# A change to a kernel

A Trainium2 kernel in raw Bass. Each change is traced through the code before it is run; then its result is given, and at the end why.

## The inputs

From the reference program:

~~~python
kernel_name = 'mk_lm_tower_d1_tok_ids768_r4_fb9ed2'
~~~

The reference program's inputs, by name, type and shape:

~~~text
x: int32 [32, 128]
mask_BS_i1_0: int32 [32, 128]
fside_BSS_graph: float32 [32, 128, 128]
L0_tok_tok_emb: float32 [30522, 192]
L0_tok_seg_emb: float32 [2, 192]
L0_tok_pos_emb: float32 [128, 192]
L0_tok_dense_w: float32 [192, 192]
L0_tok_dense_b: float32 [192]
L0_tok_ln_gamma: float32 [192]
L0_tok_ln_beta: float32 [192]
L0_attn_Wq: float32 [192, 768]
L0_attn_bq: float32 [768]
L0_attn_Wk: float32 [192, 768]
L0_attn_bk: float32 [768]
L0_attn_Wv: float32 [192, 768]
L0_attn_bv: float32 [768]
L0_attn_Wo: float32 [768, 192]
L0_attn_bo: float32 [192]
L0_ffn_Wr: float32 [8, 192]
L0_ffn_Wi: float32 [8, 768, 192]
L0_ffn_bi: float32 [8, 768]
L0_ffn_Wo: float32 [8, 192, 768]
L0_ffn_bo: float32 [8, 192]
~~~

## The kernel

This version passes the check below. Parts that the changes do not touch are left out, as marked.

~~~python
import concourse.bass as bass
from concourse import mybir
from contextlib import ExitStack
f32 = mybir.dt.float32
f32r = mybir.dt.float32r
bf16 = mybir.dt.bfloat16
i32 = mybir.dt.int32
u32 = mybir.dt.uint32
ALU = mybir.AluOpType
ACT = mybir.ActivationFunctionType
AX = mybir.AxisListType
P = 128
B, S, D = 32, 128, 192
DC = D // 2
NH, HD = 12, 64
A = NH * HD
HALF = 32
BAND = 2 * HALF + 1
G = 4
NG = B // G
SLOT = HALF + S
PITCH = NH * SLOT
HEAD_PAIRS = ((0, 4), (4, 6))
NE, F = 8, 768
FC = F // P
T = B * S
REGION = T + P
ROW = D + 2
NOWHERE = NE * REGION
TILES = (2 * T + NE * (P - 1)) // P
NO_TOKEN = 2 * T
CONSTANTS = 23
KC = 5
def wait_apart(eng, passed, sem, value):
    if not isinstance(value, int):
        value = eng.to_reg(value)
        eng.wait_ge(passed, 1)
    if not isinstance(value, int) or value > 0:
        eng.wait_ge(sem, value)
def exists(m):
    return not isinstance(m, int) or 0 <= m < B
def wait_count(eng, sem, value):
    if not isinstance(value, int) or value > 0:
        eng.wait_ge(sem, value)
def attention_block(nc, dram, route):
    x_ids, mask, graphT = dram["ids"], dram["mask"], dram["graphT"]
    out, shear, rows = dram["out"], dram["shear"], dram["rows"]
    ctx = ExitStack()
    with ctx:
        def sb(name, shape, dt=f32):
            return ctx.enter_context(nc.sbuf_tensor(name, shape, dt))
        def sem(name):
# ... lines 53 to 66 stand in the diff
        ident = sb("ident", [P, P])
        before = sb("before", [P, P], bf16)
        ones_bf = sb("ones_bf", [P, P], bf16)
        expert_i = sb("expert_i", [P, NE], i32)
        token_i = sb("token_i", [P, B], i32)
        expert_no = sb("expert_no", [P, NE])
        token_no = sb("token_no", [P, B])
        minus_half = sb("minus_half", [P, 1])
        ids = sb("ids", [P, B + G], i32)
        seg_i = sb("seg_i", [P, B + G], i32)
        seg_f = sb("seg_f", [P, B + G])
        ids4 = sb("ids4", [P, G], i32)
# ... lines 79 to 89 stand in the diff
        h_ve = sb("h_ve", [P, 1])
        h_rstd = sb("h_rstd", [P, 1])
        hn = sb("hn", [P, D])
# ... lines 93 to 100 left out
        h_res = sb("h_res", [P, B, D])
        xT = sb("xT", [P, 4, G * S], f32r)
        qT = sb("qT", [P, A // P, G * S])
        kT = sb("kT", [P, A // P, G * S])
        v = sb("v", [P, G, A])
        score = [sb(f"score{k}", [P, NH, S]) for k in range(2)]
        prob = [sb(f"prob{k}", [P, NH, S]) for k in range(2)]
# ... lines 108 to 114 left out
        probT = sb("probT", [P, NH, S])
        oT = sb("oT", [P, A // P, S])
# ... lines 117 to 140 left out
        ps_probT = [ctx.enter_context(nc.psum_tensor(f"ps_probT{i}", [P, 512], f32)) for i in range(2)]
        ps_o = ctx.enter_context(nc.psum_tensor("ps_o", [P, 1024], f32))
        ps_a = ctx.enter_context(nc.psum_tensor("ps_a", [P, 512], f32))
        ps_x = ctx.enter_context(nc.psum_tensor("ps_x", [P, 512], f32))
        ps_score = ps_s[:].rearrange("p (o i s) -> p o i s", o=2, s=S)
        ps_qk = [ps_s[:, 0:512], ps_s[:, 512:1024]]
        ps_oT = ps_o[:, 0:A].rearrange("p (c s) -> p c s", s=S)
        ps_attn = ps_o[:, A:A + D]
        ps_logits = ps_x[:, 0:NE]
        ps_rank = ps_x[:, 16:16 + NE]
        ps_total = ps_x[:, 32:32 + NE]
        ps_agg = ps_a[0:DC, 0:2 * S].rearrange("p (c s) -> p c s", s=S)
# ... lines 153 to 158 stand in the diff
        pad_zero = sem("pad_zero")
        setup_pool = sem("setup_pool")
        setup_dve = sem("setup_dve")
        w_hi = sem("w_hi")
        w_lo = sem("w_lo")
# ... lines 164 to 169 stand in the diff
        proj_mm = sem("proj_mm")
        h0_done = sem("h0_done")
        h0_rstd = sem("h0_rstd")
# ... lines 173 to 205 left out
        x2T_ev = sem("x2T_ev")
        logit_mm = sem("logit_mm")
        choice = sem("choice")
# ... lines 209 to 214 left out
        rowa_free = [sem(f"rowa_free{k}") for k in range(2)]
        rowb_free = [sem(f"rowb_free{k}") for k in range(2)]
        block = ctx.enter_context(nc.Block())
        def bcast(row):
            return bass.AP(row.tensor, row.offset, [[0, P]] + list(row.ap))
        def all_heads(stat, w=BAND):
            return stat[:].unsqueeze(2).broadcast_to([P, NH, w])
        @block.sync
# ... lines 223 to 237 stand in the diff
            sp.dma_start(w_router[:], dram["router"].rearrange("(c p) e -> p c e", p=DC)).then_inc(const_in, 16)
            sp.dma_start(w_o[:], dram["wo"].rearrange("(c p) e -> p c e", p=P)).then_inc(const_in, 16)
            sp.wait_ge(setup_pool, 1)
# ... lines 241 to 245 left out
            def store_h2(m, k):
                wait_apart(sp, setup_pool, h2_done, 3 * m + 1)
                sp.dma_start(out[bass.ds(m * S, S), :], h2[k % 2][:]).then_inc(out_free[k % 2], 16)
            def shift(c, k):
                wait_apart(sp, setup_pool, score_ev, 2 * c + 2)
                sp.dma_start(shear[0:P * PITCH].rearrange("(n h m) -> n h m", h=NH, m=SLOT)[:, :, HALF:SLOT],
                             score[k % 2][:]).then_inc(shear_out, 16)
                wait_apart(sp, setup_pool, shear_out, 16 * c + 16)
                wait_apart(sp, setup_pool, probT_mm, 3 * c - 3)
                sp.dma_start(prob[k % 2][:, :, 0:BAND],
                             bass.AP(shear.tensor, 0, [[PITCH + 1, P], [SLOT, NH], [1, BAND]])).then_inc(band_in, 16)
            def group(g):
                n = 4 * g
                if exists(n + 4):
                    for k in range(G):
                        wait_apart(sp, setup_pool, agg_mm, n + k + 1)
                        load_graph(n + 4 + k, k)
                for k in range(G):
# ... lines 264 to 266 left out
                    if exists(c - 1):
                        wait_apart(sp, setup_pool, band_in, 16 * c)
# ... lines 269 to 278 left out
        def _(pool):
            setup = [0]
            def made(ins):
                setup[0] += 1
                ins.then_inc(setup_pool, 1)
                pool.wait_ge(setup_pool, setup[0])
            made(pool.memset(prob[0][:], 0.0))
            made(pool.memset(ids[:, B:B + G], 0))
            pool.wait_ge(ids_in, 32)
            pool.tensor_copy(ids4[:], ids[:, 0:G]).then_inc(staged, 1)
            pool.wait_ge(staged, 1)
            def gather(k):
                pool.indirect_dma_start(tok[k][:], None, dram["tok_emb"],
# ... lines 292 to 294 left out
            made(pool.memset(seg_i[:, B:B + G], 0))
            made(pool.tensor_copy(seg_f[:], seg_i[:]))
            pool.tensor_copy(seg4[:], seg_f[:, 0:G]).then_inc(staged, 1)
            made(pool.memset(minus_half[:], -0.5))
            made(pool.memset(ident[:], 0.0))
            made(pool.affine_select(out=ident[:], in_=ident[:], compare_op=ALU.not_equal, fill=1.0, base=0,
# ... lines 301 to 307 left out
            made(pool.iota(token_i[:], pattern=[[S, B]], base=0, channel_multiplier=1))
            made(pool.tensor_copy(token_no[:], token_i[:]))
            made(pool.tensor_scalar(route[:], expert_no[:], float(REGION), None, ALU.mult))
            made(pool.memset(ones_bf[:], 1.0))
# ... lines 312 to 334 stand in the diff
                wait_apart(pool, setup_pool, done, 2 * n + 1)
                pool.tensor_tensor(out_[:], ve[:], minus_half[:], ALU.pow).then_inc(done, 1)
            def rstd0(a):
                rstd(h0_done, 3 * a + 3, h_mv, h_ve, h_rstd, 1e-12, h0_rstd, a)
            def affine(a, k):
                wait_apart(pool, setup_pool, hn_done, a + 1)
                pool.tensor_tensor(hg[:], hn[:], gamma[:], ALU.mult).then_inc(h1_done, 1)
                wait_apart(pool, setup_pool, h1_done, 2 * a + 1)
                pool.tensor_tensor(h1[k % 2][:], hg[:], beta[:], ALU.add).then_inc(h1_done, 1)
            def keep(a, k):
                wait_apart(pool, setup_pool, h1_done, 2 * a + 2)
                pool.tensor_tensor(h_res[:, bass.ds(a, 1), :].rearrange("p o d -> p (o d)"), h1[k % 2][:],
                                   attn_bo[:], ALU.add).then_inc(kept, 1)
            def rstd1_(a):
                rstd(h1_stat, 2 * a + 2, mv1, ve1, rstd1, 1e-5, h1_rstd, a)
            def low_part(a, k):
                wait_apart(pool, setup_pool, x_done, 3 * a + 3)
# ... lines 352 to 357 stand in the diff
                pool.tensor_copy(ids4[:], ids[:, bass.ds(4 * g + 8, G)]).then_inc(staged, 1)
                wait_apart(pool, setup_pool, staged, 2 * g + 5)
            def subtract_max(n, k):
                wait_apart(pool, setup_pool, max_done, 2 * n + 2)
# ... lines 362 to 365 left out
            def scatter(n, k):
                wait_apart(pool, setup_pool, placed, 9 * n + 9)
                pool.tensor_copy(row_a[k % 2][:, D + 1:D + 2], token_no[:, bass.ds(n, 1)]).then_inc(row_done, 1)
                wait_apart(pool, setup_pool, rowb_x, n + 1)
                pool.tensor_copy(row_b[k % 2][:, D + 1:D + 2], token_no[:, bass.ds(n, 1)]).then_inc(row_done, 1)
                wait_apart(pool, setup_pool, row_done, 2 * n + 2)
# ... lines 372 to 386 stand in the diff
                gather(k)
            def group(g):
                n = 4 * g
# ... lines 390 to 393 left out
                for k in range(G):
# ... lines 395 to 397 left out
                    if more and k == 0:
                        embed(a, 0)
                    if more and k:
                        low_part(a + (0, 0, 1, 3)[k], (0, 0, 1, 3)[k])
                    if more and k == 2:
                        affine(a + 2, 2)
                    if exists(c - 4):
                        scatter(c - 4, k)
                    if more and k < 2:
                        embed(a + k + 1, k + 1)
                        rstd0(a + k)
                        affine(a + k, k)
                    if more and k == 2:
                        rstd1_(a + 2)
                        rstd0(a + 3)
# ... lines 413 to 417 left out
                    if more and k == 1:
# ... lines 419 to 421 left out
                        embed(a + 3, 3)
                    if more and k == 2:
                        affine(a + 3, 3)
                        keep(a + 2, 2)
                        low_part(a + 2, 2)
                        rstd1_(a + 3)
                        keep(a + 3, 3)
# ... lines 429 to 439 left out
            for k in range(2):
                pool.wait_ge(rowa_free[k], 16 * (B // 2 + 1))
                pool.wait_ge(rowb_free[k], 16 * (B // 2 + 1))
        @block.scalar
        def _(act):
            for m, raw in (("q", qT), ("k", kT), ("v", v)):
                w, flat = dram["w" + m], raw[:].rearrange("p a b -> p (a b)")
                act.dma_start(flat[:, 0:A], w[0:P]).then_inc(w_in[m], 16)
                act.dma_start(flat[0:64, A:2 * A], w[P:D]).then_inc(w_in[m], 16)
                act.dma_start(flat[64:P, A:2 * A], w[0:64]).then_inc(w_in[m], 16)
# ... lines 450 to 460 stand in the diff
                               ACT.Copy).then_inc(xt_ev, 1)
            def high(m, raw):
                act.wait_ge(w_in[m], 16 * 6)
                act.activation(w_split[m][:, 0:3, :].rearrange("p c n -> p (c n)"),
                               raw[:].rearrange("p a b -> p (a b)")[:, 0:3 * A], ACT.Copy).then_inc(w_hi, 1)
                i = "qkv".index(m)
                for p in (64, 96):
                    act.activation(bias_hi[p:p + 1, i, :], bias_row[m][p:p + 1, :], ACT.Copy).then_inc(w_hi, 1)
            def qk(g, t):
                act.wait_ge(qk_mm[0], 6 * g + t + 1)
                j = 2 * t
                dst = (qT if j < 6 else kT)[:, j % 6, :]
                act.activation(dst, ps_qk[0], ACT.Copy).then_inc(qk_ev[0], 1)
            def v_low(n, k):
                act.wait_ge(v_mm[0], n + 1)
                act.activation(v[:, k, 0:A // 2], ps_v[0][:, 0:A // 2], ACT.Copy).then_inc(v_ev[0], 1)
            def scores(n, k, units=(0, 1)):
# ... lines 478 to 480 left out
                for u in units:
                    i0, i1 = HEAD_PAIRS[u]
                    act.wait_ge(score_mm, 2 * n + u + 1)
                    act.activation(by_bank[:, :, i0:i1, :], ps_score[:, :, 0:i1 - i0, :], ACT.Copy).then_inc(score_ev, 1)
            def exps(n, k):
# ... lines 486 to 488 left out
                act.activation(e_zero[:], band_max0[:], ACT.Exp, scale=-1.0).then_inc(exp_done, 1)
            def prob_t2(n, k):
                act.wait_ge(probT_mm, 3 * n + 3)
                act.activation(probT[:, 8:12, :], ps_probT[(3 * k + 2) % 2][:].rearrange("p (h s) -> p h s", s=S),
                               ACT.Copy).then_inc(probT2_ev, 1)
            def fill(n, k):
                act.wait_ge(norm_done, 5 * n + 4)
                act.activation(prob[k % 2][:, :, BAND:S], all_heads(p_zero, S - BAND), ACT.Copy).then_inc(fill_done, 1)
            def copy_row(n, k):
                act.wait_ge(x2_done, n + 1)
                act.wait_ge(rowb_free[k % 2], 8 * (n - k) + 16 * (k // 2) + 16)
                act.activation(row_b[k % 2][:, 0:D], row_a[k % 2][:, 0:D], ACT.Copy).then_inc(rowb_x, 1)
            def o_t(n, half):
                act.wait_ge(oT_mm, 2 * n + half + 1)
                c0, c1 = ((0, 4), (4, 6))[half]
                act.activation(oT[:, c0:c1, :], ps_oT[:, c0:c1, :], ACT.Copy).then_inc(oT_ev, 1)
            def x2_t(n):
                act.wait_ge(x2T_mm, n + 1)
                act.activation(x2T[:], ps_x2T, ACT.Copy).then_inc(x2T_ev, 1)
# ... lines 508 to 522 stand in the diff
                qk(0, t)
            def group(g):
                n = 4 * g
                a = n + 4
                more = exists(a)
# ... lines 528 to 538 stand in the diff
                        agg(a + (0, 1, 3)[k])
                    if exists(c - 2):
# ... lines 541 to 543 left out
                        x_t(a + 2, 2)
                    if exists(c - 2):
# ... lines 546 to 553 stand in the diff
                        qk(g + 1, 0)
                    if exists(c - 1):
# ... lines 556 to 568 stand in the diff
            group(NG - 1)
            group(NG)
        @block.vector
# ... lines 572 to 580 stand in the diff
                dve.bn_aggr(h_mv[:], h_stats[:]).then_inc(h0_done, 1)
            def norm0(a):
                dve.wait_ge(h0_rstd, 2 * a + 2)
                dve.tensor_scalar(hn[:], h0[:], h_mv[:, 0:1], h_rstd[:, 0:1], ALU.subtract, ALU.mult).then_inc(hn_done, 1)
            def stat1(a, k):
                dve.wait_ge(h1_done, 2 * a + 2)
                dve.bn_stats(stats1[:], h1[k % 2][:]).then_inc(h1_stat, 1)
                wait_apart(dve, setup_pool, h1_stat, 2 * a + 1)
                dve.bn_aggr(mv1[:], stats1[:]).then_inc(h1_stat, 1)
            def x_parts(a, k):
                dve.wait_ge(h1_rstd, 2 * a + 2)
                if k >= 2 or not isinstance(a, int):
                    dve.wait_ge(xt_mm, a - 1)
                cat = x_cat[k % 2][:].rearrange("p c s -> p (c s)")
                dve.tensor_scalar(cat[:, 0:D].bitcast(f32r), h1[k % 2][:], mv1[:, 0:1], rstd1[:, 0:1],
                                  ALU.subtract, ALU.mult).then_inc(x_done, 1)
                dve.tensor_scalar(cat[:, 2 * D:2 * D + 64].bitcast(f32r), h1[k % 2][:, P:D], mv1[:, 0:1], rstd1[:, 0:1],
                                  ALU.subtract, ALU.mult).then_inc(x_done, 1)
                dve.tensor_scalar(x_full[:], h1[k % 2][:], mv1[:, 0:1], rstd1[:, 0:1],
                                  ALU.subtract, ALU.mult).then_inc(x_done, 1)
            def low(m, raw):
                i = "qkv".index(m)
                flat = raw[:].rearrange("p a b -> p (a b)")
                dve.wait_ge(w_hi, 3 * i + 3)
                dve.tensor_tensor(w_split[m][:, 3, :], flat[:, 0:A], w_split[m][:, 0, :].bitcast(f32),
                                  ALU.subtract).then_inc(w_lo, 1)
                dve.tensor_tensor(w_split[m][0:64, 4, :], flat[0:64, A:2 * A], w_split[m][0:64, 1, :].bitcast(f32),
                                  ALU.subtract).then_inc(w_lo, 1)
                dve.memset(w_split[m][64:P, 4, :].bitcast(f32), 0.0).then_inc(w_lo, 1)
                dve.wait_ge(w_lo, 5 * i + 3)
                dve.tensor_copy(w_split[m][64:65, 4, :], bias_hi[64:65, i, :].bitcast(f32)).then_inc(w_lo, 1)
                dve.tensor_tensor(w_split[m][96:97, 4, :], bias_row[m][96:97, :], bias_hi[96:97, i, :].bitcast(f32),
                                  ALU.subtract).then_inc(w_lo, 1)
            def qk(g, t):
                dve.wait_ge(qk_mm[1], 6 * g + t + 1)
                j = 2 * t + 1
                dst = (qT if j < 6 else kT)[:, j % 6, :]
                dve.tensor_copy(dst, ps_qk[1]).then_inc(qk_ev[1], 1)
# ... lines 619 to 657 left out
            def choose(n):
                dve.wait_ge(logit_mm, n + 1)
                dve.tensor_copy(logits[:], ps_logits).then_inc(choice, 1)
                wait_apart(dve, setup_pool, choice, 8 * n + 1)
                dve.max(top[:], logits[:]).then_inc(choice, 1)
                wait_apart(dve, setup_pool, choice, 8 * n + 2)
                dve.max_index(top_i[:], top[:], logits[:]).then_inc(choice, 1)
                dve.wait_ge(choice, 8 * n + 3)
                dve.tensor_copy(top_f[:], top_i[:, 0:2]).then_inc(choice, 1)
                dve.wait_ge(choice, 8 * n + 4)
                dve.tensor_scalar(is_1[:], expert_no[:], top_f[:, 0:1], None, ALU.is_equal).then_inc(choice, 1)
                dve.tensor_scalar(is_2[:], expert_no[:], top_f[:, 1:2], None, ALU.is_equal).then_inc(choice, 1)
                dve.wait_ge(choice, 8 * n + 6)
                dve.tensor_tensor(is_any[:], is_1[:], is_2[:], ALU.add).then_inc(choice, 1)
                dve.tensor_tensor(gap[:], top[:, 1:2], top[:, 0:1], ALU.subtract).then_inc(choice, 1)
            def place(n, k):
                dve.wait_ge(rank_mm, n + 1)
                dve.wait_ge(rank_free, n + 1)
                dve.tensor_tensor(where[:], ps_rank, route[:], ALU.add).then_inc(placed, 1)
                dve.tensor_tensor(route[:], ps_total, route[:], ALU.add).then_inc(rank_free, 1)
                dve.wait_ge(placed, 9 * n + 1)
                dve.tensor_tensor(pick1[:], where[:], is_1[:], ALU.mult).then_inc(placed, 1)
                dve.tensor_tensor(pick2[:], where[:], is_2[:], ALU.mult).then_inc(placed, 1)
                dve.wait_ge(placed, 9 * n + 3)
                dve.tensor_reduce(pos_f[:, 0:1], pick1[:], AX.X, ALU.add).then_inc(placed, 1)
                dve.tensor_reduce(pos_f[:, 1:2], pick2[:], AX.X, ALU.add).then_inc(placed, 1)
                dve.wait_ge(placed, 9 * n + 5)
                dve.wait_ge(rowb_free[k % 2], 8 * (n - k) + 16 * (k // 2) + 16)
                dve.tensor_copy(pos[k % 2][:], pos_f[:]).then_inc(placed, 1)
                dve.wait_ge(e_gap_done, n + 1)
                dve.tensor_scalar(one_e[:], e_gap[:], 1.0, None, ALU.add).then_inc(placed, 1)
                dve.wait_ge(placed, 9 * n + 7)
                dve.reciprocal(row_a[k % 2][:, D:D + 1], one_e[:]).then_inc(placed, 1)
                dve.wait_ge(placed, 9 * n + 8)
                dve.tensor_tensor(row_b[k % 2][:, D:D + 1], row_a[k % 2][:, D:D + 1], e_gap[:], ALU.mult).then_inc(placed, 1)
# ... lines 693 to 706 stand in the diff
                n = 4 * g
                a = n + 4
                more = exists(a)
                for k in range(G):
                    c = n + k
# ... lines 712 to 730 stand in the diff
                        stat1(a + 2, 2)
# ... lines 732 to 747 stand in the diff
                        residual(a + 2, 2)
                    if more and k < 3:
                        stat1(a + first, first)
                    if more and k == 3:
                        for t in range(2, 6):
                            qk(g + 1, t)
# ... lines 754 to 756 left out
            group(NG - 1)
            group(NG)
# ... lines 759 to 784 stand in the diff
            TERMS = ((0, 0), (1, 1), (2, 2), (0, 3), (3, 4))
            def qk(g, j):
                bank, t = j % 2, j // 2
                if t == 0:
                    pe.wait_ge(xt_ev, 4 * g + 4)
                if t:
                    pe.wait_ge(qk_ev[bank], 6 * g + t)
                elif not isinstance(g, int) or g:
                    pe.wait_ge(score_ev, 8 * g)
                m = "q" if j < 6 else "k"
                for i, (cx, cw) in enumerate(TERMS):
                    mm = pe.matmul(ps_qk[bank], w_split[m][:, cw, (j % 6) * P:(j % 6 + 1) * P], xT[:, cx, :],
                                   start=i == 0, stop=i == KC - 1)
                mm.then_inc(qk_mm[bank], 1)
            def values(n, k, half):
                for i, (cx, cw) in enumerate(TERMS):
                    mm = pe.matmul(ps_v[half][:, 0:A // 2], xT[:, cx, k * S:(k + 1) * S],
                                   w_split["v"][:, cw, half * (A // 2):(half + 1) * (A // 2)],
                                   start=i == 0, stop=i == KC - 1)
                mm.then_inc(v_mm[half], 1)
            def values_low(n, k, mixed):
                pe.wait_ge(h0_done, 3 * mixed - 2)
                if exists(n - 4):
                    pe.wait_ge(x2T_ev, n - 3)
                values(n, k, 0)
            def values_high(n, k, turned):
                pe.wait_ge(xt_ev, turned)
# ... lines 812 to 814 left out
            def scores(g, k, u):
# ... lines 816 to 822 left out
                for i in range(i0, i1):
                    for o in range(2):
                        mm = pe.matmul(ps_score[:, o, i - i0, :], qT[64 * o:64 * o + 64, i, k * S:(k + 1) * S],
                                       kT[64 * o:64 * o + 64, i, k * S:(k + 1) * S], start=True, stop=True)
                mm.then_inc(score_mm, 1)
            def turn_prob(n, k, u):
# ... lines 829 to 836 left out
                for h in range(4 * u, 4 * u + 4):
                    mm = pe.transpose(ps_probT[i % 2][:, (h % 4) * S:(h % 4 + 1) * S], prob[k % 2][:, h, :], ident[:])
                mm.then_inc(probT_mm, 1)
            def weigh(n, k, u):
# ... lines 841 to 849 left out
                for h in range(4 * u, 4 * u + 4):
                    r = 64 * (h % 2)
                    mm = pe.matmul(ps_oT[r:r + 64, h // 2, :], v[:, k, h * HD:(h + 1) * HD], probT[:, h, :],
                                   start=True, stop=True)
                if u:
                    mm.then_inc(oT_mm, 1)
            def output(n):
                pe.wait_ge(oT_ev, 2 * n + 2)
                for c in range(A // P):
                    mm = pe.matmul(ps_attn, oT[:, c, :], w_o[:, c, :], start=c == 0, stop=c == A // P - 1)
                mm.then_inc(attn_mm, 1)
            def turn_x2(n, k, mixed):
                pe.wait_ge(x2_done, n + 1)
                pe.wait_ge(h0_done, 3 * mixed - 2)
                if exists(n + 3):
                    pe.wait_ge(v_ev[0], n + 4)
                for c in range(2):
                    mm = pe.transpose(ps_x2T[:, c, :], row_a[k % 2][:, c * DC:(c + 1) * DC], ident[:])
                mm.then_inc(x2T_mm, 1)
            def router(n, turned):
                pe.wait_ge(x2T_ev, n + 1)
                pe.wait_ge(xt_ev, turned)
                if exists(n + 3):
                    pe.wait_ge(v_ev[1], n + 4)
                pe.wait_ge(rank_free, n + 1)
                for c in range(2):
                    mm = pe.matmul(ps_logits, x2T[:, c, :], w_router[:, c, :], start=c == 0, stop=c == 1)
                mm.then_inc(logit_mm, 1)
            def rank(n):
# ... lines 879 to 892 stand in the diff
            pe.wait_ge(w_lo, 15)
            def group(g):
                n = 4 * g
                a = n + 4
                more = exists(a)
                for k in range(G):
# ... lines 899 to 907 stand in the diff
                    if exists(c):
                        scores(g, k, 0)
                    if exists(c - 4):
                        rank(c - 4)
                    if exists(c):
                        values_low(c, k, mixed[k])
                    if exists(c - 2):
# ... lines 915 to 951 stand in the diff
                group(g)
            group(NG - 1)
            group(NG)
def expert_block(nc, dram, route):
    out, rows = dram["out"], dram["rows"]
    ctx = ExitStack()
    with ctx:
        def sb(name, shape, dt=f32):
            return ctx.enter_context(nc.sbuf_tensor("ffn_" + name, shape, dt))
        def sem(name):
            return ctx.enter_context(nc.semaphore("ffn_" + name))
        w_in = sb("w_in", [DC + 1, NE, 2, F])
        w_out = sb("w_out", [P, NE, FC, D])
        out_b = sb("out_b", [P, NE, D])
        ident = sb("ident2", [P, P])
# ... lines 967 to 997 left out
        ps_xT = ctx.enter_context(nc.psum_tensor("ps_xT", [P, 512], f32))
        ps_h = [ctx.enter_context(nc.psum_tensor(f"ps_h{k}", [P, 1024], f32)) for k in range(2)]
        ps_hT = ctx.enter_context(nc.psum_tensor("ps_hT", [P, 1024], f32))
        ps_y = ctx.enter_context(nc.psum_tensor("ps_y", [P, 512], f32))
# ... lines 1002 to 1043 left out
        def _(pool):
# ... lines 1045 to 1061 left out
            def add(t, k):
# ... lines 1063 to 1160 left out
        def _(pe):
            pe.wait_ge(made_d, DVE_MADE)
            def turn_x(t, k, kx):
                pe.wait_ge(x_in[kx], 16 * (t // RING) + 16 if isinstance(t, int) else 4 * (t - kx) + 16)
                for c in range(2):
                    mm = pe.transpose(ps_xT[0:DC, (2 * k + c) * P:(2 * k + c + 1) * P], x[kx][:, c * DC:(c + 1) * DC], ident[:])
                mm.then_inc(xT_mm, 1)
            def up(t, k):
                e = pe.value_load(expert_of[0:1, bass.ds(t, 1)], min_val=0, max_val=NE - 1)
                pe.wait_ge(xT_ev, t + 1)
                for c0, c1 in ((0, 512), (512, F)):
                    for c in range(2):
                        rows_ = DC + c
                        mm = pe.matmul(ps_h[k][:, c0:c1], xT[k][0:rows_, c, :],
# ... lines 1175 to 1177 left out
            def turn_h(t, k):
                for half, (c0, c1) in enumerate(((0, 4), (4, 6))):
                    if half == 0:
                        pe.wait_ge(gelu_done, t + 1)
                    for c in range(c0, c1):
                        mm = pe.transpose(ps_hT[:, c * P:(c + 1) * P], h[k][:, c * P:(c + 1) * P], ident[:])
                    mm.then_inc(hT_mm, 1)
            def down(t, k):
                e = pe.value_load(expert_of[0:1, bass.ds(t, 1)], min_val=0, max_val=NE - 1)
                for c in range(FC):
                    if c in (0, 4):
                        pe.wait_ge(hT_ev, 2 * t + (1 if c == 0 else 2))
                    mm = pe.matmul(ps_y[:, k * 256:k * 256 + D], hT[:, c, :],
# ... lines 1191 to 1219 left out
def kernel(x, mask_BS_i1_0, fside_BSS_graph, L0_tok_tok_emb, L0_tok_seg_emb, L0_tok_pos_emb, L0_tok_dense_w,
# ... lines 1221 to 1226 left out
    def turned(a, *axes):
# ... lines 1228 to 1240 left out
    dram = {n: nc.dram_tensor(f"in_{n}", a.shape, mb.dt.from_np(a.dtype), kind="ExternalInput").ap()
            for n, a in arrays.items()}
    dram["out"] = nc.dram_tensor("out_rows", (T, D), f32, kind="ExternalOutput").ap()
    dram["shear"] = nc.dram_tensor("shear", (P * PITCH + HALF,), f32, kind="Internal").ap()
    dram["rows"] = nc.dram_tensor("rows", (NOWHERE + P, ROW), f32, kind="Internal").ap()
# ... lines 1246 to 1248 left out
~~~

## The check

Each version is built for the chip and then run in the instruction-level simulator with its race detector on. The run must end, and the outputs must be finite and agree with the reference within bounds. A version can fail by a data race, a semaphore race, a deadlock, NaN or inf, wrong values, a read of memory that it has not written, or a refusal by the build. The simulator fills memory that was never written with NaN and refuses most reads of bytes that still belong to an earlier tile. The race detector takes semaphore waits and drains, with what follows from them, as order. Queue order serves between TensorE's matmuls and transposes, except in the row-tile case below; on another engine it does not order a compute instruction's write after an earlier compute instruction's read, whatever the distance. It also counts as data races, when nothing orders them, two engines on one PSUM bank and 32-partition quadrant, reads included; two matmuls from different row tiles of one tiling mode into one bank and quadrant; and two Pool instructions in which different Q7 cores both read or both write the same 16 partitions, the cores being counted from each operand's start partition. A wait on an engine's compute instruction covers its earlier compute instructions. Most reads of SBUF or PSUM bytes last written under another tensor's name are refused, padding included.

## Change 1, to the kernel above

~~~diff
--- before.py
+++ after.py
@@ -53,14 +53,13 @@
             return ctx.enter_context(nc.semaphore(name))
         w_split = {m: sb(f"w{m}_split", [P, KC, A], f32r) for m in "qkv"}
         w_o = sb("w_o", [P, A // P, D])
-        w_dense = sb("w_dense", [DC, 2, D])
+        w_dense = sb("w_dense", [DC + 1, 2, D])
         w_router = sb("w_router", [DC, 2, NE])
         bias_row = {m: sb(f"bias_{m}", [P, A]) for m in "qkv"}
         bias_hi = sb("bias_hi", [P, 3, A], f32r)
         seg0_pos = sb("seg0_pos", [P, D])
         seg_diff = sb("seg_diff", [P, D])
         seg0 = sb("seg0", [P, D])
-        dense_b = sb("dense_b", [P, D])
         gamma = sb("gamma", [P, D])
         beta = sb("beta", [P, D])
         attn_bo = sb("attn_bo", [P, D])
@@ -79,11 +78,10 @@
         seg4 = sb("seg4", [P, G])
         tok = [sb(f"tok{k}", [P, D]) for k in range(G)]
         graph = [sb(f"graph{k}", [P, S]) for k in range(G)]
-        seg_part = sb("seg_part", [P, D])
-        seg_part2 = sb("seg_part2", [P, D])
+        seg_part = [sb(f"seg_part{k}", [P, D]) for k in range(2)]
+        seg_pos = [sb(f"seg_pos{k}", [P, D]) for k in range(2)]
         emb = [sb(f"emb{k}", [P, D]) for k in range(2)]
-        emb_b = [sb(f"emb_b{k}", [P, D]) for k in range(2)]
-        aggT = sb("aggT", [DC, 2, S])
+        aggT = sb("aggT", [DC + 1, 2, S])
         h0 = sb("h0", [P, D])
         h_stats = sb("h_stats", [P, 6])
         h_mv = sb("h_mv", [P, 2])
@@ -153,6 +151,8 @@
         ps_x2T = ps_agg
         ps_proj = ps_a[:, 2 * S:2 * S + D]
         ps_v = [ps_a, ps_x]
+        emb_in = sem("emb_in")
+        dense_in = sem("dense_in")
         const_in = sem("const_in")
         ids_in = sem("ids_in")
         w_in = {m: sem(f"w{m}_in") for m in "qkv"}
@@ -164,6 +164,7 @@
         graph_in = [sem(f"graph_in{k}") for k in range(G)]
         tok_in = [sem(f"tok_in{k}") for k in range(G)]
         staged = sem("staged")
+        seg_done = sem("seg_done")
         emb_done = sem("emb_done")
         agg_mm = sem("agg_mm")
         agg_ev = sem("agg_ev")
@@ -223,15 +224,16 @@
         def _(sp):
             sp.dma_start(ids[:, 0:B], x_ids).then_inc(ids_in, 16)
             sp.dma_start(seg_i[:, 0:B], mask).then_inc(ids_in, 16)
-            sp.dma_start(seg0_pos[:], dram["pos_emb"]).then_inc(const_in, 16)
-            sp.dma_start(seg0[:], bcast(dram["seg_emb"][0])).then_inc(const_in, 16)
-            sp.dma_start(seg_diff[:], bcast(dram["seg_emb"][1])).then_inc(const_in, 16)
-            sp.dma_start(dense_b[:], bcast(dram["dense_b"])).then_inc(const_in, 16)
+            sp.dma_start(seg0_pos[:], dram["pos_emb"]).then_inc(emb_in, 16)
+            sp.dma_start(seg0[:], bcast(dram["seg_emb"][0])).then_inc(emb_in, 16)
+            sp.dma_start(seg_diff[:], bcast(dram["seg_emb"][1])).then_inc(emb_in, 16)
             def load_graph(n, k):
                 sp.dma_start(graph[k][:], graphT[n]).then_inc(graph_in[k], 16)
-            for k in range(G):
+            load_graph(0, 0)
+            sp.dma_start(w_dense[0:DC], dram["dense_w"].rearrange("(c p) e -> p c e", p=DC)).then_inc(dense_in, 16)
+            sp.dma_start(w_dense[DC:DC + 1, 1, :], dram["dense_b"].rearrange("(o n) -> o n", o=1)).then_inc(dense_in, 16)
+            for k in range(1, G):
                 load_graph(k, k)
-            sp.dma_start(w_dense[:], dram["dense_w"].rearrange("(c p) e -> p c e", p=DC)).then_inc(const_in, 16)
             sp.dma_start(gamma[:], bcast(dram["ln_gamma"])).then_inc(const_in, 16)
             sp.dma_start(beta[:], bcast(dram["ln_beta"])).then_inc(const_in, 16)
             sp.dma_start(attn_bo[:], bcast(dram["attn_bo"])).then_inc(const_in, 16)
@@ -312,23 +314,18 @@
             made(pool.memset(before[:], 1.0))
             made(pool.affine_select(out=before[:], in_=before[:], compare_op=ALU.is_ge, fill=0.0, base=-1,
                                     pattern=[[1, P]], channel_multiplier=-1))
-            pool.wait_ge(const_in, 16 * 10)
+            pool.wait_ge(emb_in, 16 * 3)
             made(pool.tensor_tensor(seg0_pos[:], seg0_pos[:], seg0[:], ALU.add))
             made(pool.tensor_tensor(seg_diff[:], seg_diff[:], seg0[:], ALU.subtract))
             assert setup[0] == CONSTANTS
-            for i, free in enumerate(rowa_free + rowb_free):
-                pool.dma_start(rows[NOWHERE + i:NOWHERE + i + 1, 0:P], ident[0:1, :]).then_inc(free, 16)
             def embed(a, k):
                 wait_apart(pool, setup_pool, agg_mm, a - 1)
                 wait_apart(pool, setup_pool, h0_done, 3 * a - 5)
-                pool.tensor_scalar(seg_part[:], seg_diff[:], seg4[:, k:k + 1], None, ALU.mult).then_inc(emb_done, 1)
-                wait_apart(pool, setup_pool, emb_done, 4 * a + 1)
-                pool.tensor_tensor(seg_part2[:], seg_part[:], seg0_pos[:], ALU.add).then_inc(emb_done, 1)
-                wait_apart(pool, setup_pool, emb_done, 4 * a + 2)
+                wait_apart(pool, setup_pool, seg_done, a + 1)
+                pool.tensor_tensor(seg_pos[k % 2][:], seg_part[k % 2][:], seg0_pos[:], ALU.add).then_inc(emb_done, 1)
+                wait_apart(pool, setup_pool, emb_done, 2 * a + 1)
                 wait_apart(pool, setup_pool, tok_in[k], 4 * (a - k) + 16)
-                pool.tensor_tensor(emb[k % 2][:], tok[k][:], seg_part2[:], ALU.add).then_inc(emb_done, 1)
-                wait_apart(pool, setup_pool, emb_done, 4 * a + 3)
-                pool.tensor_tensor(emb_b[k % 2][:], emb[k % 2][:], dense_b[:], ALU.add).then_inc(emb_done, 1)
+                pool.tensor_tensor(emb[k % 2][:], tok[k][:], seg_pos[k % 2][:], ALU.add).then_inc(emb_done, 1)
             def rstd(var_sem, value, mv, ve, out_, eps, done, n):
                 wait_apart(pool, setup_pool, var_sem, value)
                 pool.tensor_scalar(ve[:], mv[:, 1:2], eps, None, ALU.add).then_inc(done, 1)
@@ -352,6 +349,7 @@
                 flat = x_cat[k % 2][:].rearrange("p c s -> p (c s)")
                 pool.tensor_tensor(flat[:, D:2 * D], x_full[:], flat[:, 0:D], ALU.subtract).then_inc(x_lo, 1)
             def stage_seg(g):
+                wait_apart(pool, setup_pool, seg_done, 4 * g + 4)
                 pool.tensor_copy(seg4[:], seg_f[:, bass.ds(4 * g + 4, G)]).then_inc(staged, 1)
                 wait_apart(pool, setup_pool, staged, 2 * g + 4)
             def stage_ids(g):
@@ -372,15 +370,24 @@
                 for row, free, c in ((row_a, rowa_free, 0), (row_b, rowb_free, 1)):
                     pool.indirect_dma_start(rows, bass.IndirectOffsetOnAxis(ap=pos[k % 2][:, c:c + 1], axis=0),
                                             row[k % 2][:], None).then_inc(free[k % 2], 16)
-            pool.wait_ge(staged, 2)
-            for k in range(G):
-                embed(k, k)
-                rstd0(k)
-                affine(k, k)
-                rstd1_(k)
-                low_part(k, k)
-                keep(k, k)
-            pool.wait_ge(emb_done, 4 * G)
+            for k in range(G + 2):
+                if k < G:
+                    embed(k, k)
+                if 0 < k <= G:
+                    rstd0(k - 1)
+                if k == 1:
+                    pool.wait_ge(const_in, 16 * 5)
+                if 1 < k:
+                    rstd1_(k - 2)
+                if 0 < k <= G:
+                    affine(k - 1, k - 1)
+                if 1 < k:
+                    low_part(k - 2, k - 2)
+                if 0 < k <= G:
+                    keep(k - 1, k - 1)
+            for i, free in enumerate(rowa_free + rowb_free):
+                pool.dma_start(rows[NOWHERE + i:NOWHERE + i + 1, 0:P], ident[0:1, :]).then_inc(free, 16)
+            pool.wait_ge(emb_done, 2 * G)
             pool.tensor_copy(ids4[:], ids[:, G:2 * G]).then_inc(staged, 1)
             pool.wait_ge(staged, 3)
             for k in range(G):
@@ -450,11 +457,14 @@
                 act.dma_start(flat[:, 2 * A:3 * A], w[64:D]).then_inc(w_in[m], 16)
                 for p in (64, 96):
                     act.dma_start(bias_row[m][p:p + 1, :], dram["b" + m].rearrange("(o n) -> o n", o=1)).then_inc(w_in[m], 16)
+            def segment(a, k):
+                wait_count(act, emb_done, 2 * a - 3)
+                act.activation(seg_part[k % 2][:], seg_diff[:], ACT.Copy, scale=seg4[:, k:k + 1]).then_inc(seg_done, 1)
             def agg(a):
                 act.wait_ge(agg_mm, a + 1)
                 if not isinstance(a, int) or a:
                     act.wait_ge(proj_mm, a)
-                act.activation(aggT[:], ps_agg, ACT.Copy).then_inc(agg_ev, 1)
+                act.activation(aggT[0:DC], ps_agg, ACT.Copy).then_inc(agg_ev, 1)
             def x_t(a, k):
                 act.wait_ge(xt_mm, a + 1)
                 act.activation(xT[:, :, k * S:(k + 1) * S], ps_x[:].rearrange("p (c s) -> p c s", s=S),
@@ -508,15 +518,21 @@
             def exp_gap(n):
                 act.wait_ge(choice, 8 * n + 8)
                 act.activation(e_gap[:], gap[:], ACT.Exp).then_inc(e_gap_done, 1)
+            act.wait_ge(setup_pool, CONSTANTS)
+            act.wait_ge(staged, 2)
+            segment(0, 0)
+            segment(1, 1)
             agg(0)
             high("q", qT)
+            segment(2, 2)
             agg(1)
+            high("k", kT)
+            segment(3, 3)
             x_t(0, 0)
-            high("k", kT)
             agg(2)
             x_t(1, 1)
+            high("v", v)
             agg(3)
-            high("v", v)
             x_t(2, 2)
             x_t(3, 3)
             for t in range(6):
@@ -528,11 +544,18 @@
                 for k in range(G):
                     c = n + k
                     k1, k2, k3 = (k + 3) % G, (k + 2) % G, (k + 1) % G
+                    if more and k == 0:
+                        act.wait_ge(staged, 2 * g + 4)
+                        segment(a, 0)
+                    if more and k < 3:
+                        segment(a + k + 1, k + 1)
                     if exists(c):
                         scores(c, k, (0,))
                         v_low(c, k)
                     if exists(c - 1):
                         exps(c - 1, k1)
+                    if exists(c - 3):
+                        x2_t(c - 3)
                     if exists(c):
                         scores(c, k, (1,))
                     if more and k < 3:
@@ -546,8 +569,6 @@
                         o_t(c - 2, 1)
                     if more and k:
                         x_t(a + (0, 0, 1, 3)[k], (0, 0, 1, 3)[k])
-                    if exists(c - 3):
-                        x2_t(c - 3)
                     if more and k == 1:
                         agg(a + 2)
                     if more and k == 3:
@@ -556,13 +577,10 @@
                         fill(c - 1, k1)
                     if exists(c - 3):
                         copy_row(c - 3, k3)
-                    if more and k == 3:
-                        for t in range(1, 5):
-                            qk(g + 1, t)
-                    if exists(c - 3):
                         exp_gap(c - 3)
                     if more and k == 3:
-                        qk(g + 1, 5)
+                        for t in range(1, 6):
+                            qk(g + 1, t)
             group(0)
             with act.Fori(1, NG - 1) as g:
                 group(g)
@@ -572,9 +590,8 @@
         def _(dve):
             def residual(a, k):
                 dve.wait_ge(proj_mm, a + 1)
-                dve.wait_ge(emb_done, 4 * a + 4)
                 wait_count(dve, hn_done, a)
-                dve.tensor_tensor(h0[:], ps_proj, emb_b[k % 2][:], ALU.add).then_inc(h0_done, 1)
+                dve.tensor_tensor(h0[:], ps_proj, emb[k % 2][:], ALU.add).then_inc(h0_done, 1)
                 dve.wait_ge(h0_done, 3 * a + 1)
                 dve.bn_stats(h_stats[:], h0[:]).then_inc(h0_done, 1)
                 wait_apart(dve, setup_pool, h0_done, 3 * a + 2)
@@ -693,14 +710,19 @@
             dve.sem_inc(rank_free, 1)
             for s_ in out_free:
                 dve.sem_inc(s_, 16)
+            dve.memset(aggT[DC:DC + 1], 1.0).then_inc(setup_dve, 1)
             dve.wait_ge(setup_pool, CONSTANTS)
-            for k in range(G):
-                residual(k, k)
-                norm0(k)
-                stat1(k, k)
-                x_parts(k, k)
-                if k < 3:
-                    low("qkv"[k], (qT, kT, v)[k])
+            for k in range(G + 1):
+                if k < G:
+                    residual(k, k)
+                if k:
+                    stat1(k - 1, k - 1)
+                if k < G:
+                    norm0(k)
+                if k:
+                    x_parts(k - 1, k - 1)
+                if k in (1, 2, 3):
+                    low("qkv"[k - 1], (qT, kT, v)[k - 1])
             for t in range(6):
                 qk(0, t)
             def group(g):
@@ -712,19 +734,19 @@
                     k1, k2, k3 = (k + 3) % G, (k + 2) % G, (k + 1) % G
                     if exists(c - 1):
                         maximum(c - 1, k1)
-                    if more and k:
-                        x_parts(a + (0, 0, 1, 3)[k], (0, 0, 1, 3)[k])
                     if exists(c - 2):
                         prob_t(c - 2, k2, 0)
                         prob_t(c - 2, k2, 1)
-                    if more and k == 2:
-                        norm0(a + 2)
                     if exists(c - 4):
                         place(c - 4, k)
                     if exists(c - 3):
                         norm2(c - 3, k3)
+                    if more and k == 2:
+                        norm0(a + 2)
                     if exists(c):
                         v_high(c, k)
+                    if more and k:
+                        x_parts(a + (0, 0, 1, 3)[k], (0, 0, 1, 3)[k])
                     if exists(c - 1):
                         normalise(c - 1, k1)
                     if more and k == 2:
@@ -732,16 +754,16 @@
                     if more and k < 3:
                         first = (0, 1, 3)[k]
                         residual(a + first, first)
+                    if exists(c - 3):
+                        choose(c - 3)
                     if more and k == 3:
                         qk(g + 1, 0)
+                    if more and k < 3:
+                        norm0(a + first)
                     if exists(c - 2):
                         residual2(c - 2, k2)
-                    if more and k < 3:
-                        norm0(a + first)
                     if more and k == 3:
                         qk(g + 1, 1)
-                    if exists(c - 3):
-                        choose(c - 3)
                     if more and k == 2:
                         x_parts(a + 2, 2)
                     if more and k == 1:
@@ -759,26 +781,28 @@
         @block.tensor
         def _(pe):
             def mix(a, k, c):
-                pe.wait_ge(emb_done, 4 * a + 3)
+                pe.wait_ge(emb_done, 2 * a + 2)
                 pe.wait_ge(graph_in[k], 4 * (a - k) + 16)
                 wait_count(pe, h0_done, 3 * a - 2)
                 if c is not None:
                     pe.wait_ge(v_ev[0], c + 1)
                     if exists(c - 3):
-                        pe.wait_ge(x2T_ev, c - 3 + (k == 2))
+                        pe.wait_ge(x2T_ev, c - 2)
                 for c in range(2):
                     mm = pe.matmul(ps_agg[:, c, :], emb[k % 2][:, c * DC:(c + 1) * DC], graph[k][:], start=True, stop=True)
                 mm.then_inc(agg_mm, 1)
             def project(a):
                 pe.wait_ge(agg_ev, a + 1)
                 for c in range(2):
-                    mm = pe.matmul(ps_proj, aggT[:, c, :], w_dense[:, c, :], start=c == 0, stop=c == 1)
+                    mm = pe.matmul(ps_proj, aggT[0:DC + c, c, :], w_dense[0:DC + c, c, :], start=c == 0, stop=c == 1)
                 mm.then_inc(proj_mm, 1)
             def turn_x(a, k, c=None):
                 pe.wait_ge(x_lo, a + 1)
                 wait_count(pe, xt_ev, a)
                 if c is not None:
                     pe.wait_ge(v_ev[1], c + 1)
+                    if exists(c - 3):
+                        pe.wait_ge(choice, 8 * c - 23)
                 for c in range(4):
                     mm = pe.transpose(ps_x[:, c * S:(c + 1) * S], x_cat[k % 2][:, c, :], ident[:])
                 mm.then_inc(xt_mm, 1)
@@ -879,14 +903,16 @@
                 pe.wait_ge(choice, 8 * n + 7)
                 pe.matmul(ps_rank, before[:], is_any[:], start=True, stop=True)
                 pe.matmul(ps_total, ones_bf[:], is_any[:], start=True, stop=True).then_inc(rank_mm, 1)
-            pe.wait_ge(const_in, 16 * 10)
             pe.wait_ge(setup_pool, CONSTANTS)
-            for k in range(G):
-                mix(k, k, None)
-                project(k)
-                if k:
-                    turn_x(k - 1, k - 1)
-            turn_x(3, 3)
+            pe.wait_ge(setup_dve, 1)
+            pe.wait_ge(dense_in, 32)
+            for k in range(G + 2):
+                if k < G:
+                    mix(k, k, None)
+                    project(k)
+                if 1 < k:
+                    turn_x(k - 2, k - 2)
+            pe.wait_ge(const_in, 16 * 5)
             pe.wait_ge(w_lo, 10)
             for j in range(12):
                 qk(0, j)
@@ -899,9 +925,7 @@
                     c = n + k
                     k2, k3 = (k + 2) % G, (k + 1) % G
                     mixed = [a + j for j in (0, 1, 3, 4)] if more else [B] * 4
-                    mixed_after = [a + j for j in (1, 2, 4, 4)] if more else [B] * 4
                     turned = [a + j for j in (0, 0, 1, 2)] if more else [B] * 4
-                    turned_after = [a + j for j in (0, 1, 2, 4)] if more else [B] * 4
                     if exists(c - 2):
                         turn_prob(c - 2, k2, 0)
                         turn_prob(c - 2, k2, 1)
@@ -915,37 +939,36 @@
                         weigh(c - 2, k2, 0)
                     if exists(c):
                         values_high(c, k, turned[k])
+                    if exists(c - 3):
+                        turn_x2(c - 3, k3, mixed[k])
+                    if exists(c):
                         scores(g, k, 1)
                     if more and k < 3:
                         mix(a + (0, 1, 3)[k], (0, 1, 3)[k], c)
-                    if more and k == 3:
-                        turn_x(a + 2, 2, c)
                     if exists(c - 2):
                         turn_prob(c - 2, k2, 2)
+                    if exists(c - 3):
+                        router(c - 3, turned[k])
+                    if exists(c - 2):
                         weigh(c - 2, k2, 1)
                     if more and k < 3:
                         project(a + (0, 1, 3)[k])
+                    if more and k == 3:
+                        turn_x(a + 2, 2, c)
                     if exists(c - 2):
                         weigh(c - 2, k2, 2)
                     if more and k:
                         turn_x(a + (0, 0, 1, 3)[k], (0, 0, 1, 3)[k], c)
-                    if exists(c - 3):
-                        turn_x2(c - 3, k3, mixed_after[k])
                     if more and k == 3:
                         qk(g + 1, 0)
                         qk(g + 1, 1)
                     if exists(c - 2):
                         output(c - 2)
-                    if more and k == 3:
-                        qk(g + 1, 2)
                     if more and k == 1:
                         mix(a + 2, 2, c)
-                    if exists(c - 3):
-                        router(c - 3, turned_after[k])
-                    if more and k == 1:
                         project(a + 2)
                     if more and k == 3:
-                        for j in range(3, 12):
+                        for j in range(2, 12):
                             qk(g + 1, j)
             group(0)
             with pe.Fori(1, NG - 1) as g:
~~~

### Trace

1. The hunks, in order.
   - Buffers: `w_dense` and `aggT` grow to 97 partitions. `dense_b`, `emb_b` and `seg_part2` go. `seg_part` and `seg_pos` become pairs.
   - Semaphores: `emb_in`, `dense_in` and `seg_done` are added.
   - SP: three embedding loads move to `emb_in`. The dense weights and bias row move to `dense_in`, after graph 0.
   - Pool setup waits `emb_in`; the dummy `rows` DMAs move after the prologue. `embed` makes two increments of `emb_done` instead of four.
   - `stage_seg` waits `seg_done`. The Pool prologue becomes a skewed loop of G + 2 trips.
   - ACT: new `segment`; `agg` writes `aggT[0:DC]`; the prologue is reordered, and in the group `x2_t`, `exp_gap` and `qk` move.
   - DVE: `residual` reads `emb` and drops one wait. A ones row is set in `aggT`, the prologue is skewed, and the group is reordered.
   - PE: `mix`, `project` and `turn_x` change waits or shapes. The prologue is a skewed loop, and the group moves `turn_x2`, `router` and `turn_x`.

2. Do the load counts match? `const_in` keeps gamma, beta, attn_bo, w_router and w_o: five loads, matching `16 * 5`. `emb_in` has three loads, matching `16 * 3`. `dense_in` has two, matching 32. The setup still ends at 23 because no `made` line was added or removed. The counts close.

3. Is the bias row written before use? `project` uses `aggT[0:DC + c, c, :]` and `w_dense[0:DC + c, c, :]`, so c = 0 reads 96 partitions and c = 1 reads 97. Partition 96 of `w_dense` at c = 1 comes from the second `dense_in` load. Partition 96 of `aggT` comes from `dve.memset(aggT[DC:DC + 1], 1.0)`, counted by `setup_dve`. PE waits `setup_dve` 1 and `dense_in` 32 before the first `mix`. Partition 96 of `w_dense` at c = 0 is never written and never read. ACT's later `aggT[0:DC]` writes leave partition 96 alone. This closes.

4. Are the segment buffers ordered? `segment(a)` waits `emb_done` 2a - 3, which is the first increment of `embed(a-2)`, the reader of the same `seg_part` slot. For a = 2 that is 1; for a = 3 it is 3. `embed(a)` waits `seg_done` a + 1. `seg_pos[k % 2]` is rewritten after `agg_mm` a - 1, meaning `mix(a-2)`, which itself waited `emb_done` 2(a-2) + 2, the completion of the last read of that slot. `seg4` is rewritten only after `seg_done` 4g + 4; for g = 0 that is 4, all four prologue segments. All close.

5. `residual` lost `dve.wait_ge(emb_done, 4 * a + 4)` and now reads `emb`. Who orders the read? `proj_mm` a + 1 comes from `project(a)`, behind `mix(a)` on PE, and `mix(a)` waited `emb_done` 2a + 2. The rewrite of `emb` by `embed(a+2)` waits `h0_done` 3a + 1. Both directions are held.

6. Pool against DVE in the skewed prologue: can `affine(2)` overwrite `h1[0]` too soon? At Pool trip 3 it follows `low_part(0)` of trip 2, which waited `x_done` 3, so `x_parts(0)` has read. `keep(0)` is on Pool earlier than the `hg` write of `affine(2)`, and `h1_done` 5 on that write covers it. `hn` is rewritten by `norm0(1)` after `stat1(0)` waited `h1_done` 2. No race appears here.

7. Progress of the prologue across PE and ACT is run by hand. PE issues: trip 0 `mix(0)`, `project(0)`; trip 1 `mix(1)`, `project(1)`; trip 2 `mix(2)`, `project(2)`, then `turn_x(0, 0)`, since `if 1 < k: turn_x(k - 2, k - 2)` follows `project(k)`. ACT issues: `segment(0)`, `segment(1)`, `agg(0)`, `high("q")`, `segment(2)`, `agg(1)`, `high("k")`, `segment(3)`, `x_t(0, 0)`, `agg(2)`, `x_t(1, 1)`, `high("v")`, `agg(3)`, and so on.

8. First trips. `mix(0)` waits `emb_done` 2, given after `seg_done` 1. `agg(0)` sees `agg_mm` 1 and gives `agg_ev` 1; `project(0)` gives `proj_mm` 1; `residual(0)` gives `h0_done` 1. `segment(2)` needs `emb_done` 1, which is met. `mix(1)` needs `emb_done` 4 and `h0_done` 1. `agg(1)` needs `agg_mm` 2 and `proj_mm` 1, and gives `agg_ev` 2. `project(1)` gives `proj_mm` 2. `segment(3)` needs `emb_done` 3, met by `embed(1)`.

9. Now ACT stands at `x_t(0, 0)`: `act.wait_ge(xt_mm, a + 1)`, so `xt_mm` 1. The increment is in `turn_x(0, 0)`: `mm.then_inc(xt_mm, 1)`. PE reaches that only after `project(2)`. `mix(2)` can run: `emb_done` 6 from `embed(2)`, which needs `agg_mm` 1, `h0_done` 1 and `seg_done` 3, and `h0_done` 4 from `residual(1)`. Then `project(2)` begins with `pe.wait_ge(agg_ev, a + 1)`, that is 3.

10. Can `agg_ev` reach 3 without ACT passing `x_t(0, 0)`? Only `agg` increments it: `agg(0)` and `agg(1)` give 2, and `agg(2)` stands behind `x_t(0, 0)` on ACT. So ACT waits for `xt_mm` 1 from a PE instruction behind `project(2)`, and PE waits for `agg_ev` 3 from an ACT instruction behind `x_t(0, 0)`. Each engine has its own instruction stream and these waits sit in program order, so neither can go past. Could TensorE reordering help? The Trainium skill's TensorE page limits that reordering to pulling LDWEIGHTS ahead; matmuls stay in program order.

11. Before the change PE did `turn_x(k - 1, k - 1)` in trip k, so `turn_x(0)` came in trip 1, ahead of `project(2)`, and ACT's order of `x_t(0)` before `agg(2)` fitted it. The new skew of two on PE met an ACT list that still has a skew of one. `xt_mm` has no printed pre-increment; `x_parts` and `x_t` both count from real transposes.

12. The remaining places, briefly. In the steady state `turn_x` gains `choice` 8c - 23, which is 8(c-3) + 1, the copy of the logits out of `ps_x`. `mix` waits `x2T_ev` c - 2, which is `x2_t(c-3)`. Both counts fit `turn_x2(c-3)` and `router(c-3)` now being earlier on PE. The group is never reached.

13. Weighing: the cycle of steps 9 and 10 is met in the prologue on every schedule, and no race or unwritten read was found ahead of it. The forecast is that PE stops at `project(2)` and ACT at `x_t(0, 0)`, and the run cannot end.

Verdict before the run: it deadlocks (chance of passing: 3 in 100).

### Result

The version deadlocked.

~~~text
DeadlockException: Deadlock detected!
simulate(): machine quiescent with 34 timeline(s) still parked — deadlock:
  core 0 I-1270: parked on SemWait { wait: SyncWait { sync_type: semaphore, id: 135, ant_name: Some("xt_mm"), wait_mode: sem_ge_imm, wait_value: Some(1), wait_reg: None }, receive_overhead_ns: 8 }
  core 0 I-1896: parked on SemWait { wait: SyncWait { sync_type: semaphore, id: 125, ant_name: Some("proj_mm"), wait_mode: sem_ge_imm, wait_value: Some(3), wait_reg: None }, receive_overhead_ns: 11 }
  core 0 I-3262: parked on SemWait { wait: SyncWait { sync_type: semaphore, id: 124, ant_name: Some("agg_ev"), wait_mode: sem_ge_imm, wait_value: Some(3), wait_reg: None }, receive_overhead_ns: 29 }
  core 0 I-458: parked on SemWait { wait: SyncWait { sync_type: semaphore, id: 126, ant_name: Some("h0_done"), wait_mode: sem_ge_imm, wait_value: Some(9), wait_reg: None }, receive_overhead_ns: 35 }
[cut]
~~~

## Trying a fix

Step 10 found it: `xt_mm` 1 is ACT's `x_t(0, 0)`, `agg_ev` 3 PE's `project(2)`, `proj_mm` 3 DVE's `residual(2)`, `h0_done` 9 Pool's `rstd0(2)`. The message is cut. `x_t(1, 1)` before `agg(3)` repeats the slip; ACT must take both new skews.

~~~diff
--- before.py
+++ after.py
@@ -529,9 +529,9 @@
             high("k", kT)
             segment(3, 3)
+            agg(2)
             x_t(0, 0)
-            agg(2)
-            x_t(1, 1)
             high("v", v)
             agg(3)
+            x_t(1, 1)
             x_t(2, 2)
             x_t(3, 3)
~~~

ACT now gives `agg_ev` 3 before it needs `turn_x(0, 0)`, and `agg_ev` 4 before `turn_x(1, 1)`, as PE issues them. `high("v", v)` still precedes `agg(3)`, and no count or buffer changes. The hidden risk is the regrouped steady state, never yet reached: Pool's `embed(a + 3, 3)` waits for ACT's next trip, and some waits there stand in lines left out. The printed waits close, so passing is likelier than not. Chance of passing: 77 in 100.

The patched version passed the check.

The pass confirms that ACT's reordered prologue fits PE's skew and that the regrouped steady state ends without a race, the risk left open by lines not printed; the patched version was not run on a chip. The patch cures the fault. It adds no wait and keeps the rest of the change; only ACT's own prologue order gives way. Neither move was tested alone, and no further place to mend shows.

## Why change 1 failed

The rule comes from two pages of the Trainium skill. By the architecture page each engine follows its own instruction stream, and by the page on debugging hangs a set of semaphore waits that cannot be satisfied hangs the kernel. A chip would hang too, though that was not run. Before the change, PE's `turn_x(k - 1, k - 1)` came ahead of the next trip's `project`, which protected ACT's old order.

The trace in hindsight. The decision fell in steps 9 and 10, where the two blocked waits were set against each other; step 11 rightly named the changed skew as the origin.

The closures in steps 3 to 6 (ones row, segment slots, the dropped `residual` wait, `h1` reuse) were not settled by the deadlocked run, which stopped inside the prologue. The patched version keeps those lines and passed. Step 12 checked the group counts only briefly; the patched version passed with them as well.

To carry over. When a change reorders one engine's waits and increments, as a new prologue skew does, list the order of the matching producers and consumers on every other engine. Then check that no cycle closes, over two engines or more, in which each engine waits for an increment that the next issues only behind its own blocked wait.
